# A change to a kernel

A Trainium2 kernel in raw Bass. Each change is traced through the code before it is run; then its result is given, and at the end why.

## The inputs

From the reference program:

~~~python
kernel_name = 'mk_seq_preln_d1_jaxref_r4_ef20d3'
_drawn_inputs = setup_inputs
def setup_inputs(seed: int=0):
    np.random.seed(seed)
    _w = jnp.asarray
    def _L0_attn_setup():
        import jax, jax.numpy as jnp
        import numpy as np
        B, L, DM, ED, N, R, K = (2, 256, 256, 512, 16, 64, 4)
        key = jax.random.key(seed)
        ks = jax.random.split(key, 8)
        s = 0.02
        x = jax.random.normal(ks[0], (B, L, DM), jnp.float32)
        in_proj_w = jax.random.normal(ks[1], (2 * ED, DM), jnp.float32) * s
        conv_w = jax.random.normal(ks[2], (ED, 1, K), jnp.float32) * 0.3
        x_proj_w = jax.random.normal(ks[3], (R + 2 * N, ED), jnp.float32) * s
        dt_proj_w = jax.random.normal(ks[4], (ED, R), jnp.float32) * R ** (-0.5)
        dt_proj_b = jax.random.uniform(ks[5], (ED,), jnp.float32, minval=-4.6, maxval=-2.3)
        A_log = jnp.log(jnp.tile(jnp.arange(1, N + 1, dtype=jnp.float32), (ED, 1)))
        D = jnp.ones((ED,), jnp.float32)
        out_proj_w = jax.random.normal(ks[6], (DM, ED), jnp.float32) * s
        return dict(x=x, in_proj_w=in_proj_w, conv_w=conv_w, x_proj_w=x_proj_w, dt_proj_w=dt_proj_w, dt_proj_b=dt_proj_b, A_log=A_log, D=D, out_proj_w=out_proj_w)
    _L0_attn_in = _L0_attn_setup()
    def _L0_ffn_setup():
        import jax, jax.numpy as jnp
        import numpy as np
        D_MODEL = 256
        EXPERT_DIM = 128
        N_EXPERTS = 8
        TOP_K = 2
        def _sq_relu(h):
            return jnp.square(jax.nn.relu(h))
        key = jax.random.key(seed)
        ks = jax.random.split(key, 6)
        s = 0.02
        x = jax.random.normal(ks[0], (2, 512, D_MODEL), dtype=jnp.float32)
        Ws1 = jax.random.normal(ks[1], (D_MODEL, EXPERT_DIM), dtype=jnp.float32) * s
        Ws2 = jax.random.normal(ks[2], (EXPERT_DIM, D_MODEL), dtype=jnp.float32) * s
        W1 = jax.random.normal(ks[3], (N_EXPERTS, D_MODEL, EXPERT_DIM), dtype=jnp.float32) * s
        W2 = jax.random.normal(ks[4], (N_EXPERTS, EXPERT_DIM, D_MODEL), dtype=jnp.float32) * s
        Wr = jax.random.normal(ks[5], (D_MODEL, N_EXPERTS), dtype=jnp.float32) * s
        return {'x': x, 'Ws1': Ws1, 'Ws2': Ws2, 'W1': W1, 'W2': W2, 'Wr': Wr}
    _L0_ffn_in = _L0_ffn_setup()
    _d = {'L0_attn_x': _L0_attn_in['x'], 'L0_attn_in_proj_w': _L0_attn_in['in_proj_w'], 'L0_attn_conv_w': _L0_attn_in['conv_w'], 'L0_attn_x_proj_w': _L0_attn_in['x_proj_w'], 'L0_attn_dt_proj_w': _L0_attn_in['dt_proj_w'], 'L0_attn_dt_proj_b': _L0_attn_in['dt_proj_b'], 'L0_attn_A_log': _L0_attn_in['A_log'], 'L0_attn_D': _L0_attn_in['D'], 'L0_attn_out_proj_w': _L0_attn_in['out_proj_w'], 'L0_ffn_Ws1': _L0_ffn_in['Ws1'], 'L0_ffn_Ws2': _L0_ffn_in['Ws2'], 'L0_ffn_W1': _L0_ffn_in['W1'], 'L0_ffn_W2': _L0_ffn_in['W2'], 'L0_ffn_Wr': _L0_ffn_in['Wr']}
    _x0 = _d['L0_attn_x']
    _d['L0_attn_x'] = jax.random.normal(jax.random.fold_in(jax.random.key(seed), 1), (8, 1024, 256), dtype=_x0.dtype)
    del _x0
    return _d
def setup_inputs(seed=0):
    import zlib
    import numpy as np
    out = dict(_drawn_inputs(seed))
    spreads = {'L0_attn_D': (1.0, 0.2)}
    factors = {}
    for name, (base, spread) in spreads.items():
        noise = np.random.default_rng([zlib.crc32(name.encode()), seed]).standard_normal(out[name].shape)
        drawn = base * np.exp(spread * noise) if base else spread * noise
        out[name] = jnp.asarray(drawn.astype(out[name].dtype))
    for name, factor in factors.items():
        out[name] = (out[name] * factor).astype(out[name].dtype)
    return out
~~~

## The kernel

This version passes the check below. Parts that the changes do not touch are left out, as marked.

~~~python
from contextlib import ExitStack
import concourse.bass as bass
from concourse import mybir
F32 = mybir.dt.float32
BF16 = mybir.dt.bfloat16
I32 = mybir.dt.int32
ALU = mybir.AluOpType
ACT = mybir.ActivationFunctionType
P = 128
CH = 512
EPS = 1e-5
HR = 3
LAG = 2
DR = 4
class Track:
    def __init__(self, sem, amount=1):
        self.sem, self.amount, self.names, self.at = sem, amount, {}, 0
        self.closed = False
    def mark(self, name):
        if name in self.names:
            if self.names[name] == 1:
                self.closed = True
                self.at = 0
            assert self.names[name] == self.at + 1, (name, self.names[name], self.at)
        else:
            assert not self.closed, name
            self.names[name] = self.at + 1
        self.at += 1
    def value(self, name, seq):
        if isinstance(seq, int) and seq < 0:
            return None
        return (seq * len(self.names) + self.names[name]) * self.amount
def mamba_moe(nc, x, in_wT, conv_w, x_wT, dt_wT, dt_b, A_log, D, out_wT, Ws1, Ws2, W1, W2, Wr, out):
    NB, L, DM = x.shape
    ED = out_wT.shape[0]
    N = A_log.shape[1]
    K = conv_w.shape[2]
    R = dt_wT.shape[0]
    F = Ws1.shape[1]
    NE = Wr.shape[1]
    G = ED // P
    KD = DM // P
    TB = CH // P
    HV = L // CH
    NQ = NB * HV
    FX = R + 2 * N
    NG2 = G // 2
    STEPS = NG2 * N
# ... lines 49 to 53 left out
    with ExitStack() as ctx:
        def sb(name, shape, dt=F32):
# ... lines 56 to 58 left out
        def sem(name):
            return ctx.enter_context(nc.semaphore(name))
        w_in = sb("w_in", [P, KD, 2 * ED])
        w_conv = sb("w_conv", [P, G, K])
        w_diag = sb("w_diag", [P, G, K, P])
        w_x = sb("w_x", [P, G, FX])
        w_dt = sb("w_dt", [FX, ED])
        b_dt = sb("b_dt", [P, G])
        a_log = sb("a_log", [P, G, N])
        a_neg = sb("a_neg", [P, G, N])
        d_skip = sb("d_skip", [P, G])
        w_out = sb("w_out", [P, G, DM])
        w_s1 = sb("w_s1", [P, KD, F])
        w_s2 = sb("w_s2", [P, DM])
        w_r = sb("w_r", [P, KD, NE])
        ident = sb("ident", [P, P])
        sel = sb("sel", [FX, N, P], BF16)
        mhalf = sb("mhalf", [P, TB])
        xt = sb("xt", [P, TB, DM])
# ... lines 78 to 81 left out
        xnT = sb("xnT", [P, KD, CH])
        xp = sb("xp", [P, G, K - 1 + CH])
        xc = [sb(f"xc{h}", [P, G, CH]) for h in range(HV)]
        gate = [sb(f"gate{h}", [P, TB, ED]) for h in range(HV)]
        delta = [sb(f"delta{h}", [P, G, CH]) for h in range(HV)]
        u = [sb(f"u{h}", [P, G, CH]) for h in range(HV)]
        dbc = sb("dbc", [FX, CH])
        xt_flat = xt[:, :, :].rearrange("p t d -> p (t d)")
        bc_r = xt_flat[0:FX, 0:CH]
        bc_hi = xt_flat[0:FX, CH:CH + CH // 2].bitcast(BF16)
        bc_mid = xt_flat[0:FX, CH + CH // 2:2 * CH].bitcast(BF16)
        bc3 = [sb(f"bc3_{h}", [FX, CH], BF16) for h in range(HV)]
        cb = sb("cb", [P, N, CH])
        bx = [sb(f"bx{i}", [P, 2, CH]) for i in range(2)]
# ... lines 96 to 98 left out
        ygT = sb("ygT", [P, G, CH])
# ... lines 100 to 105 left out
        x2n = ygT_flat[:, 0:TB * DM].rearrange("p (t d) -> p t d", t=TB)
        x2T = ygT_flat[:, TB * DM:TB * DM + KD * CH].rearrange("p (k t) -> p k t", k=KD)
        hT = ygT_flat[:, 0:CH]
        lg = sb("lg", [P, TB, NE])
        top8 = sb("top8", [P, TB, 8])
        gap = sb("gap", [P, TB])
        p_top = sb("p_top", [P, TB])
        is_top = sb("is_top", [P, TB, NE])
        prob = sb("prob", [P, NQ, TB, NE])
        any_p = sb("any_p", [P, 1])
        ones = sb("ones", [P, 1])
        flag = sb("flag", [1, 1], I32)
        Y = [pb("Y0"), pb("Y1")]
# ... lines 119 to 126 stand in the diff
            "bb": Track(sem("m_bb")), "da": Track(sem("m_da")), "bx": Track(sem("m_bx")),
            "sc": Track(sem("m_sc")), "hl": Track(sem("m_hl")), "hc": Track(sem("m_hc")),
# ... lines 129 to 134 stand in the diff
            "qa": Track(sem("q_a")), "ot": Track(sem("o_t")), "oa": Track(sem("o_a")),
            "ov": Track(sem("o_v")), "og": Track(sem("o_g")), "qo": Track(sem("q_o"), 16),
            "q2": Track(sem("q_x2"), 16),
            "ri": Track(sem("r_in"), 16), "ra": Track(sem("r_acc"), 16), "ro": Track(sem("r_out"), 16),
            "rt": Track(sem("r_t")), "rs": Track(sem("r_a")), "rv": Track(sem("r_v")),
        }
        where = {}
        queues = {}
        q = None
        s_carry = {"V": sem("carry_v"), "G": sem("carry_g"), "S": sem("carry_s")}
        def op(engine, make, after=(), done=None, r=0, carrier=False):
            if done:
                T[done[0]].mark((done[1], r % HV))
                where[done[1]] = T[done[0]]
            def run(e, b):
                for name, c in after:
                    track = where[name]
                    v = track.value((name, c % HV), b + c // HV)
                    if v is not None:
                        e.wait_ge(track.sem, v)
                        if engine == "S" and not isinstance(v, int):
                            e.sem_inc(s_carry[engine], 1)
                if carrier and engine != "S" and after and not isinstance(b, int):
                    e.sem_inc(s_carry[engine], 1)
                ins = make(e, b)
                if done:
                    ins.then_inc(T[done[0]].sem, T[done[0]].amount)
            q.setdefault(engine, []).append(run)
        deferred = []
        def later(f):
            deferred.append(f)
# ... lines 166 to 171 stand in the diff
            tv, tg = pre + "v", pre + "g"
            for t in range(TB):
                op("V", lambda e, b, t=t: e.bn_stats(stt[:, t, :], src[:, t, :]),
                   after=ready if t == 0 else (), done=(tv, f"{pre}_st{t}"), r=r)
            for t in range(TB):
                w = [(f"{pre}_st{t}", r)]
                if t == 0:
                    w.append((f"{pre}_ve", r - 1))
                op("V", lambda e, b, t=t: e.bn_aggr(mvt[:, t, :], stt[:, t, :]),
                   after=w, done=(tv, f"{pre}_mv{t}"), r=r, carrier=True)
            op("G", lambda e, b: e.tensor_scalar(vet[:, :], mvt[:, :, 1], EPS, None, ALU.add),
               after=[(f"{pre}_mv{TB - 1}", r), (f"{pre}_rstd", r - 1)], done=(tg, f"{pre}_ve"), r=r, carrier=True)
            op("G", lambda e, b: e.tensor_tensor(rt[:, :], vet[:, :], mhalf[:, :], ALU.pow),
               after=[(f"{pre}_ve", r), (f"{pre}_n{TB - 1}", r - 1)], done=(tg, f"{pre}_rstd"), r=r)
        def norm_apply(pre, r, src, dst, mvt, rt, freed):
            tv = pre + "v"
            for t in range(TB):
# ... lines 189 to 202 stand in the diff
        def prep_stats(r):
            norm_stats("p", r, xt, st, mv, ve, rstd, [("x", r)])
# ... lines 205 to 212 stand in the diff
                op("A", lambda e, b: e.activation(
                    halo, halo0[:, :, :], ACT.Copy),
                   after=[("cv3_mm", r - 1), ("halo", r - 1)], done=("pa", "halo"), r=r)
            else:
# ... lines 217 to 247 stand in the diff
               after=[("cv3", r)], done=("pa", "xc"), r=r)
        def gate_silu(r):
            h = r % HV
            op("A", lambda e, b: e.activation(gate[h][:, :, :], gate[h][:, :, :], ACT.Silu),
# ... lines 252 to 266 stand in the diff
               after=[("dbc", r), (f"cb{N // 4 - 1}", r - 2)], done=("pc", "c_out"), r=r)
            op("A", lambda e, b: e.activation(bc_hi[lo:hi, :], dbc[lo:hi, :], ACT.Copy),
# ... lines 269 to 289 stand in the diff
            if part == 0:
                op("A", lambda e, b: e.activation(u[h][:, :, :], u[h][:, :, :], ACT.Exp, scale=-1.0),
                   after=[(f"sp{G - 1}", r)], done=("pa", "se"), r=r)
# ... lines 293 to 306 stand in the diff
                later(lambda g=g: op("A", lambda e, b: e.activation(
                    xc[h][:, g, :], xc[h][:, g, :], ACT.Copy, scale=d_skip[:, g:g + 1]),
                    after=[(f"u{pair}", r), ("xw_mm", r)],
                    done=(ta, f"dxc{pair}" if g % 2 else f"dxc{pair}_"), r=r))
        def prep_cb(r, j):
            h = r % HV
            op("S", lambda e, b: e.dma_start(cb[:, 4 * j:4 * j + 4, :],
# ... lines 314 to 338 left out
        def main_exp(s, r):
            pair, n = divmod(s, N)
# ... lines 341 to 346 left out
        def main_bx(s, r):
            pair, n = divmod(s, N)
            h = r % HV
            op("V", lambda e, b: e.tensor_tensor(
                bx[s % 2][:, :, :], u[h][:, 2 * pair:2 * pair + 2, :],
                BB[s % 2][:, :].rearrange("p (o t) -> p o t", o=1).broadcast_to([P, 2, CH]), ALU.mult),
               after=[(f"bb{s}", r), after_step("sc", s, r, 2, "_1")] + ([(f"u{pair}", r)] if n == 0 else []),
               done=("bx", f"bx{s}"), r=r)
        def main_scan(s, r, g):
            h = r % HV
            first = 0.0 if h == 0 else hlast[:, s, g:g + 1]
            wait = [(f"da{s}_{g}", r)]
            if g == 0:
                wait += [(f"bx{s}", r), last_user("hc", s, r)]
                if h:
                    wait.append((f"hl{s}", r - 1))
            op("V", lambda e, b: e.tensor_tensor_scan(
                hs[ring(s, r)][:, g, :], DA[s % DR][g][:, :], bx[s % 2][:, g, :], first, ALU.mult, ALU.add),
               after=wait, done=("sc", f"sc{s}_{g}"), r=r)
        def main_keep(s, r):
            if r % HV == 0:
                op("V", lambda e, b: e.tensor_copy(hlast[:, s, :], hs[ring(s, r)][:, :, CH - 1]),
                   after=[(f"sc{s}_1", r)], done=("hl", f"hl{s}"), r=r)
        def main_times_c(s, r):
            n = s % N
            op("G", lambda e, b: e.tensor_tensor(
# ... lines 373 to 375 left out
               + ([(f"cb{n // 4}", r)] if s < N and n % 4 == 0 else []),
               done=("hc", f"hc{s}"), r=r)
        def y_at(t, g):
            return Y[t // 2][:, (t % 2) * 2 * P + g * P:(t % 2) * 2 * P + (g + 1) * P]
        def main_start(pair, r):
            h = r % HV
            for t in range(TB):
# ... lines 383 to 389 stand in the diff
                       after=w, done=("y0", f"dx{pair}") if t == TB - 1 and g else None, r=r)
        def main_sum(s, r):
            n = s % N
            for t in range(TB):
                for g in range(2):
                    op("T", lambda e, b, t=t, g=g: e.matmul(
                        y_at(t, g), hc[ring(s, r)][:, g, t * P:(t + 1) * P], ident[:, :], is_transpose=True,
# ... lines 397 to 399 left out
        def post_gate(r, pair):
            h = r % HV
            for k in range(2):
                part = gate[h][:, 2 * k:2 * k + 2, pair * 2 * P:(pair + 1) * 2 * P]
                op("V", lambda e, b, k=k, part=part: e.tensor_tensor(
                    part, part, Y[k][:, :].rearrange("p (t c) -> p t c", t=2), ALU.mult),
                   after=[(f"y{pair * N + N - 1}", r), ("gate", r)] if k == 0 else (),
# ... lines 407 to 455 stand in the diff
                   after=[("lg", r)] if t == 0 else (), done=("ov", f"top{t}"), r=r, carrier=True)
            op("V", lambda e, b: e.tensor_tensor(gap[:, :], top8[:, :, 1], top8[:, :, 0], ALU.subtract),
# ... lines 458 to 463 stand in the diff
               after=[("p_den", r)], done=("ov", "p_top"), r=r)
            op("V", lambda e, b: e.tensor_scalar(p_top[:, :], p_top[:, :], 1.0, None, ALU.is_ge),
               after=[("p_top", r)], done=("ov", "p_tr"), r=r)
            op("V", lambda e, b: e.tensor_tensor(
                is_top[:, :, :], lg[:, :, :], top8[:, :, 0:1].broadcast_to([P, TB, NE]), ALU.is_ge),
               done=("ov", "is_top"), r=r)
            op("V", lambda e, b: e.tensor_tensor(
                prob[:, chunk(b, r), :, :] if isinstance(b, int) else
                prob[:, bass.ds(chunk(b, r), 1), :, :].rearrange("p o t n -> p (o t) n"),
# ... lines 473 to 498 stand in the diff
        pq = sb("pq", [P, TB, NE])
# ... lines 500 to 525 stand in the diff
                        f(r2, *args)
            if s == N + LAG - 1:
                post_gate(r, 0)
            if s == STEPS - 1:
                flush()
        def half(r, prep, post, post2, load):
            for s in range(STEPS):
# ... lines 533 to 550 left out
                side(s, r, prep, post, post2, load)
        def alone(items, r):
            for s in range(STEPS):
                flush()
                for at, f, *args in items:
                    if at == s:
                        f(r, *args)
# ... lines 558 to 577 stand in the diff
            "p (e k f) -> p e k f", e=NE, k=KD)
        wr2 = cb[:, :, :].rearrange("p n t -> p (n t)")[:, NE * KD * F:NE * KD * F + NE * DM].rearrange(
            "p (e d) -> p e d", e=NE)
        PREV = -HV
        def routed():
            op("V", lambda e, b: e.tensor_copy(pq[:, :, :], prob[:, b, :, :] if isinstance(b, int) else
                                               prob[:, bass.ds(b, 1), :, :].rearrange("p o t n -> p (o t) n")),
# ... lines 585 to 611 left out
                    op("V", lambda e, b, t=t, x_=x_: e.scalar_tensor_tensor(
                        out=x1[:, t, :], in0=Y[t // 2][:, (t % 2) * DM:(t % 2 + 1) * DM],
                        scalar=pq[:, t, x_:x_ + 1], in1=x1[:, t, :], op0=ALU.mult, op1=ALU.add),
                       after=([("r_pq", 0), ("r_acc", 0)] if x_ == 0 and t == 0 else []) +
                       [(f"r_y{x_}_mm{t // 2}", 0)] + ([(f"r_acc{x_ - 1}_{t}", 0)] if x_ else []),
                       done=("rv", f"r_acc{x_}_{t}"))
# ... lines 618 to 634 left out
        def run_routed(e, name):
            e.wait_ge(s_f, 3)
            some = e.value_load(flag[0:1, 0:1], min_val=0, max_val=1)
            with e.If(some > 0):
                if name == "S":
                    e.wait_ge(T["qo"].sem, 16 * NQ)
                    e.wait_ge(T["q2"].sem, 16 * NQ)
                    e.wait_ge(T["hc"].sem, STEPS * NQ)
# ... lines 643 to 651 left out
                if name == "S":
                    e.wait_ge(T["ro"].sem, 16 * NQ)
        def run(e, name):
            for f in first.get(name, ()):
                f(e, 0)
            with e.Fori(1, NB - 1) as b:
                for f in middle.get(name, ()):
                    f(e, b)
# ... lines 660 to 682 stand in the diff
            e.wait_ge(T["q2"].sem, 16 * NQ)
# ... lines 684 to 714 stand in the diff
            e.tensor_reduce(any_p[:, :], prob[:, :, :, :].rearrange("p q t n -> p (q t n)"),
                            mybir.AxisListType.X, ALU.max).then_inc(s_f, 1)
            e.wait_ge(s_f, 2)
            e.tensor_scalar(flag[:, :], PA[0:1, 0:1], 1.0, None, ALU.min).then_inc(s_f, 1)
# ... lines 719 to 735 stand in the diff
            run_routed(e, "T")
_INS = [("x", "L0_attn_x", None), ("in_wT", "L0_attn_in_proj_w", (1, 0)), ("conv_w", "L0_attn_conv_w", None),
        ("x_wT", "L0_attn_x_proj_w", (1, 0)), ("dt_wT", "L0_attn_dt_proj_w", (1, 0)),
        ("dt_b", "L0_attn_dt_proj_b", None), ("A_log", "L0_attn_A_log", None), ("D", "L0_attn_D", None),
        ("out_wT", "L0_attn_out_proj_w", (1, 0)), ("Ws1", "L0_ffn_Ws1", None), ("Ws2", "L0_ffn_Ws2", None),
        ("W1", "L0_ffn_W1", None), ("W2", "L0_ffn_W2", None), ("Wr", "L0_ffn_Wr", None)]
def kernel(**inputs):
# ... lines 743 to 753 left out
    shape = inputs["L0_attn_x"].shape
# ... lines 755 to 758 left out
~~~

## The check

Each version is built for the chip and then run in the instruction-level simulator with its race detector on. The run must end, and the outputs must be finite and agree with the reference within bounds. A version can fail by a data race, a semaphore race, a deadlock, NaN or inf, wrong values, a read of memory that it has not written, or a refusal by the build. The simulator fills memory that was never written with NaN and refuses most reads of bytes that still belong to an earlier tile. The race detector takes semaphore waits and drains, with what follows from them, as order. Queue order serves between TensorE's matmuls and transposes, except in the row-tile case below; on another engine it does not order a compute instruction's write after an earlier compute instruction's read, whatever the distance. It also counts as data races, when nothing orders them, two engines on one PSUM bank and 32-partition quadrant, reads included; two matmuls from different row tiles of one tiling mode into one bank and quadrant; and two Pool instructions in which different Q7 cores both read or both write the same 16 partitions, the cores being counted from each operand's start partition. A wait on an engine's compute instruction covers its earlier compute instructions. Most reads of SBUF or PSUM bytes last written under another tensor's name are refused, padding included.

## Change 1, to the kernel above

~~~diff
--- before.py
+++ after.py
@@ -119,8 +119,10 @@
         BB = [pb("BB0"), pb("BB1")]
         DA = [[pb("DA0"), pb("DA1")]] + [[sb(f"da{i}_{g}", [P, CH]) for g in range(2)] for i in range(1, DR)]
         PA, PB = pb("PA"), pb("PB")
+        s_win = sem("s_win")
         s_w = sem("s_w")
         s_g = sem("s_g")
+        s_sel = sem("s_sel")
         s_v0 = sem("s_v0")
         s_a0 = sem("s_a0")
         T = {
@@ -129,6 +131,7 @@
             "y": Track(sem("m_y")), "y0": Track(sem("m_y0")), "yg": Track(sem("m_yg")),
             "px": Track(sem("p_x"), 16), "pt": Track(sem("p_t")), "pv": Track(sem("p_v")),
             "pa": Track(sem("p_a")), "pg": Track(sem("p_g")),
+            "zt": Track(sem("z_t")), "za": Track(sem("z_a")),
             "pv2": Track(sem("p_v2")), "pa2": Track(sem("p_a2")),
             "pc": Track(sem("p_c"), 16), "cb": Track(sem("p_cb"), 16),
             "qx": Track(sem("q_x"), 16), "qt": Track(sem("q_t")), "qv": Track(sem("q_v")),
@@ -166,6 +169,19 @@
         def flush():
             while deferred:
                 deferred.pop(0)()
+        THROUGH_PA = ["p_trc0", "p_trc1"] + [f"xp{g}" for g in range(G)] + [f"cv{g}" for g in range(G)] + \
+            ["dbc"] + [f"sp{g}" for g in range(G)] + [f"z{t}" for t in range(TB)]
+        THROUGH_PB = [f"yt{g}" for g in range(G)] + ["x1_0", "x1_1", "o_trc0", "o_trc1", "lg", "hr", "o0", "o1"]
+        wide = {"PA": None, "PB": None}
+        def bank_of(which, name, r):
+            through, bank = (THROUGH_PA, PA) if which == "PA" else (THROUGH_PB, PB)
+            i = through.index(name)
+            if wide[which]:
+                n = len(wide[which])
+                if i >= n:
+                    return wide[which][i % n], [(through[i - n], r)]
+                return wide[which][i], [(f"bx{STEPS - 1}", r), (through[-1], r - 1)] if which == "PB" else []
+            return bank, [(through[i - 1], r) if i else (through[-1], r - 1)]
         def chunk(b, r):
             return b * HV + r
         def norm_stats(pre, r, src, stt, mvt, vet, rt, ready):
@@ -189,14 +205,15 @@
                 op("V", lambda e, b, t=t: e.tensor_scalar(
                     dst[:, t, :], src[:, t, :], mvt[:, t, 0:1], rt[:, t:t + 1], ALU.subtract, ALU.mult),
                    after=([(f"{pre}_rstd", r)] + freed) if t == 0 else (), done=(tv, f"{pre}_n{t}"), r=r)
-        def transposed(pre, k, r, src, dst, bank, freed, bank_free):
+        def transposed(pre, k, r, src, dst, which, freed):
+            bank, free = bank_of(which, f"{pre}_trc{k}", r)
             for t in range(TB):
                 op("T", lambda e, b, t=t: e.transpose(
                     bank[:, t * P:(t + 1) * P], src[:, t, k * P:(k + 1) * P], ident[:, :]),
-                   after=[(f"{pre}_n{t}", r)] + (bank_free if t == 0 else []),
+                   after=[(f"{pre}_n{t}", r)] + (free if t == 0 else []),
                    done=(pre + "t", f"{pre}_tr{k}") if t == TB - 1 else None, r=r)
             later(lambda: op("A", lambda e, b: e.activation(dst[:, k, :], bank[:, :], ACT.Copy),
-               after=[(f"{pre}_tr{k}", r)] + freed, done=(pre + "a", f"{pre}_trc{k}"), r=r))
+                             after=[(f"{pre}_tr{k}", r)] + freed, done=(pre + "a", f"{pre}_trc{k}"), r=r))
         def prep_load(r):
             op("S", lambda e, b: e.dma_start(xt[:, :, :], x_v[chunk(b, r)]),
                after=[("b_lo", r - 1), ("b_mid0", r - 1)], done=("px", "x"), r=r, carrier=True)
@@ -205,8 +222,7 @@
         def prep_norm(r):
             norm_apply("p", r, xt, xt, mv, rstd, [])
         def prep_transpose(r, k):
-            bank_free = [("z3", r - 1)] if k == 0 else [("p_trc0", r)]
-            transposed("p", k, r, xt, xnT, PA, [("z3_mm", r - 1)], bank_free)
+            transposed("p", k, r, xt, xnT, "PA", [("z3_mm", r - 1)])
         def prep_halo(r):
             halo = xp[:, :, 0:K - 1]
             if r % HV == 0:
@@ -217,31 +233,34 @@
                 op("A", lambda e, b: e.activation(halo, xp[:, :, CH:CH + K - 1], ACT.Copy),
                    after=[("cv3_mm", r - 1), ("xp3", r - 1)], done=("pa", "halo"), r=r)
         def prep_in(r, g):
+            bank, free = bank_of("PA", f"xp{g}", r)
             for k in range(KD):
-                op("T", lambda e, b, k=k: e.matmul(PA[:, :], w_in[:, k, g * P:(g + 1) * P], xnT[:, k, :],
+                op("T", lambda e, b, k=k: e.matmul(bank[:, :], w_in[:, k, g * P:(g + 1) * P], xnT[:, k, :],
                                                    start=(k == 0), stop=(k == KD - 1)),
-                   after=[("p_trc1" if g == 0 else f"xp{g - 1}", r)] if k == 0 else (),
+                   after=[("p_trc1", r)] + free if k == 0 else (),
                    done=("pt", f"xp{g}_mm") if k == KD - 1 else None, r=r)
-            later(lambda: op("A", lambda e, b: e.activation(xp[:, g, K - 1:], PA[:, :], ACT.Copy),
-               after=[(f"xp{g}_mm", r), ("halo", r)], done=("pa", f"xp{g}"), r=r))
+            later(lambda: op("A", lambda e, b: e.activation(xp[:, g, K - 1:], bank[:, :], ACT.Copy),
+                             after=[(f"xp{g}_mm", r), ("halo", r)], done=("pa", f"xp{g}"), r=r))
         def prep_z(r, t):
+            bank, free = bank_of("PA", f"z{t}", r)
             for k in range(KD):
                 op("T", lambda e, b, k=k: e.matmul(
-                    PA[:, :], xnT[:, k, t * P:(t + 1) * P], w_in[:, k, ED:2 * ED],
+                    bank[:, :], xnT[:, k, t * P:(t + 1) * P], w_in[:, k, ED:2 * ED],
                     start=(k == 0), stop=(k == KD - 1)),
-                   after=[(f"sp{G - 1}" if t == 0 else f"z{t - 1}", r)] if k == 0 else (),
-                   done=("pt", f"z{t}_mm") if k == KD - 1 else None, r=r)
-            later(lambda: op("A", lambda e, b: e.activation(gate[r % HV][:, t, :], PA[:, :], ACT.Copy),
-               after=[(f"z{t}_mm", r), ("yt3_mm", r - 2)], done=("pa", f"z{t}"), r=r))
+                   after=free if k == 0 else (),
+                   done=("zt", f"z{t}_mm") if k == KD - 1 else None, r=r)
+            later(lambda: op("A", lambda e, b: e.activation(gate[r % HV][:, t, :], bank[:, :], ACT.Copy),
+                             after=[(f"z{t}_mm", r), ("yt3_mm", r - 2)], done=("za", f"z{t}"), r=r))
         def prep_conv(r, g, part):
+            bank, free = bank_of("PA", f"cv{g}", r)
             for k in range(part * K // 2, (part + 1) * K // 2):
-                op("T", lambda e, b, k=k: e.matmul(PA[:, :], w_diag[:, g, k, :], xp[:, g, k:k + CH],
+                op("T", lambda e, b, k=k: e.matmul(bank[:, :], w_diag[:, g, k, :], xp[:, g, k:k + CH],
                                                    start=(k == 0), stop=(k == K - 1)),
-                   after=[(f"xp{G - 1}" if g == 0 else f"cv{g - 1}", r)] if k == 0 else (),
+                   after=[(f"xp{g}", r)] + free if k == 0 else (),
                    done=("pt", f"cv{g}_mm") if k == K - 1 else None, r=r)
             if part:
-                later(lambda: op("A", lambda e, b: e.activation(xc[r % HV][:, g, :], PA[:, :], ACT.Copy),
-                   after=[(f"cv{g}_mm", r), ("dx1", r - 2)], done=("pa", f"cv{g}"), r=r))
+                later(lambda: op("A", lambda e, b: e.activation(xc[r % HV][:, g, :], bank[:, :], ACT.Copy),
+                                 after=[(f"cv{g}_mm", r), ("dx1", r - 2)], done=("pa", f"cv{g}"), r=r))
         def prep_silu(r):
             h = r % HV
             op("A", lambda e, b: e.activation(xc[h][:, :, :], xc[h][:, :, :], ACT.Silu),
@@ -252,15 +271,17 @@
                after=[("z3", r)], done=("pa2", "gate"), r=r)
         def prep_x_mm(r, part):
             h = r % HV
+            bank, free = bank_of("PA", "dbc", r)
             for g in range(part * G // 2, (part + 1) * G // 2):
-                op("T", lambda e, b, g=g: e.matmul(PA[0:FX, :], w_x[:, g, :], xc[h][:, g, :],
+                op("T", lambda e, b, g=g: e.matmul(bank[0:FX, :], w_x[:, g, :], xc[h][:, g, :],
                                                    start=(g == 0), stop=(g == G - 1)),
-                   after=[("xc", r), (f"cv{G - 1}", r)] if g == 0 else (),
+                   after=[("xc", r)] + free if g == 0 else (),
                    done=("pt", "xw_mm") if g == G - 1 else None, r=r)
-        def prep_x(r):
-            h = r % HV
-            lo, hi = FX - 2 * N, FX
-            op("A", lambda e, b: e.activation(dbc[:, :], PA[0:FX, :], ACT.Copy),
+        lo, hi = FX - 2 * N, FX
+        def prep_x_out(r):
+            h = r % HV
+            bank, _ = bank_of("PA", "dbc", r)
+            op("A", lambda e, b: e.activation(dbc[:, :], bank[0:FX, :], ACT.Copy),
                after=[("xw_mm", r), ("dt3_mm", r - 1), ("b_r", r - 1), ("c_out", r - 1)],
                done=("pa", "dbc"), r=r)
             op("S", lambda e, b: e.dma_start(c_dram[h], dbc[R + N:FX, :]),
@@ -269,21 +290,27 @@
                after=[("dbc", r), ("p_tr1", r)], done=("pa", "b_hi"), r=r)
             op("A", lambda e, b: e.activation(bc3[h][0:32, :], dbc[lo:hi, :], ACT.Copy),
                after=[(f"bb{STEPS - 1}", r - 2)], done=("pa", "b_hi0"), r=r)
+        def prep_b_rest(r):
             op("V", lambda e, b: e.tensor_tensor(bc_r[lo:hi, :], dbc[lo:hi, :], bc_hi[lo:hi, :], ALU.subtract),
                after=[("b_hi", r), ("b_mid0", r - 1)], done=("pv", "b_r"), r=r)
+        def prep_b_mid(r):
+            h = r % HV
             op("A", lambda e, b: e.activation(bc_mid[lo:hi, :], bc_r[lo:hi, :], ACT.Copy),
                after=[("b_r", r)], done=("pa", "b_mid"), r=r)
             op("A", lambda e, b: e.activation(bc3[h][32:64, :], bc_r[lo:hi, :], ACT.Copy),
                after=(), done=("pa", "b_mid0"), r=r)
+        def prep_b_low(r):
+            h = r % HV
             op("V", lambda e, b: e.tensor_tensor(bc3[h][lo:hi, :], bc_r[lo:hi, :], bc_mid[lo:hi, :], ALU.subtract),
                after=[("b_mid", r), (f"bb{STEPS - 1}", r - 2)], done=("pv", "b_lo"), r=r)
         def prep_dt(r, g):
             h = r % HV
-            op("T", lambda e, b: e.matmul(PA[:, :], w_dt[:, g * P:(g + 1) * P], dbc[:, :], start=True, stop=True),
-               after=[("dbc" if g == 0 else f"sp{g - 1}", r)], done=("pt", f"dt{g}_mm"), r=r)
-            op("A", lambda e, b: e.activation(delta[h][:, g, :], PA[:, :], ACT.Identity, bias=b_dt[:, g:g + 1]),
+            bank, free = bank_of("PA", f"sp{g}", r)
+            op("T", lambda e, b: e.matmul(bank[:, :], w_dt[:, g * P:(g + 1) * P], dbc[:, :], start=True, stop=True),
+               after=[("dbc", r)] + free, done=("pt", f"dt{g}_mm"), r=r)
+            op("A", lambda e, b: e.activation(delta[h][:, g, :], bank[:, :], ACT.Identity, bias=b_dt[:, g:g + 1]),
                after=[(f"dt{g}_mm", r), (f"da{STEPS - 1}_1", r - 2), ("u1", r - 2)], done=("pa", f"dt{g}"), r=r)
-            op("A", lambda e, b: e.activation(u[h][:, g, :], PA[:, :], ACT.Abs, bias=b_dt[:, g:g + 1]),
+            op("A", lambda e, b: e.activation(u[h][:, g, :], bank[:, :], ACT.Abs, bias=b_dt[:, g:g + 1]),
                after=[(f"bx{STEPS - 1}", r - 2)], done=("pa", f"sp{g}"), r=r)
         def prep_softplus(r, part):
             h = r % HV
@@ -293,14 +320,18 @@
             else:
                 op("A", lambda e, b: e.activation(u[h][:, :, :], u[h][:, :, :], ACT.Ln, bias=1.0),
                    after=[("se", r)], done=("pa", "sl"), r=r)
-        def prep_products(r, pair):
+        def prep_delta(r, pair):
             h = r % HV
             pr = slice(2 * pair, 2 * pair + 2)
-            tv, ta = ("pv2", "pa2") if pair else ("pv", "pa")
+            tv = "pv2" if pair else "pv"
             op("V", lambda e, b: e.scalar_tensor_tensor(
                 out=delta[h][:, pr, :], in0=delta[h][:, pr, :], scalar=0.0, in1=u[h][:, pr, :],
                 op0=ALU.max, op1=ALU.add),
                after=[("sl", r)], done=(tv, f"delta{pair}"), r=r)
+        def prep_u(r, pair):
+            h = r % HV
+            pr = slice(2 * pair, 2 * pair + 2)
+            tv, ta = ("pv2", "pa2") if pair else ("pv", "pa")
             op("V", lambda e, b: e.tensor_tensor(u[h][:, pr, :], delta[h][:, pr, :], xc[h][:, pr, :], ALU.mult),
                after=[(f"delta{pair}", r), ("xc", r)], done=(tv, f"u{pair}"), r=r)
             for g in (2 * pair, 2 * pair + 1):
@@ -383,7 +414,7 @@
                 for g in range(2):
                     w = []
                     if t == 0 and g == 0:
-                        w = [("yg0", r) if pair else ("yg1", r - 1), (f"dxc{pair}", r)]
+                        w = [("yg0", r) if pair else ("yg1", r - 1), (f"dxc{pair}", r), ("z3", r)]
                     op("T", lambda e, b, t=t, g=g: e.matmul(
                         y_at(t, g), xc[h][:, 2 * pair + g, t * P:(t + 1) * P], ident[:, :], is_transpose=True,
                         start=(t % 2 == 0 and g == 0), stop=False, skip_group_check=True),
@@ -407,49 +438,51 @@
                    done=("yg", f"yg{pair}" if k else f"yg{pair}_"), r=r)
         def post_back(r, g):
             h = r % HV
+            bank, free = bank_of("PB", f"yt{g}", r)
             for t in range(TB):
-                op("T", lambda e, b, t=t: e.transpose(PB[:, t * P:(t + 1) * P], gate[h][:, t, g * P:(g + 1) * P],
+                op("T", lambda e, b, t=t: e.transpose(bank[:, t * P:(t + 1) * P], gate[h][:, t, g * P:(g + 1) * P],
                                                       ident[:, :]),
-                   after=[("yg0", r), ("yg1", r), (f"yt{g - 1}", r) if g else ("o1", r - 1)] if t == 0 else (),
+                   after=[("yg0", r), ("yg1", r)] + free if t == 0 else (),
                    done=("qt", f"yt{g}_mm") if t == TB - 1 else None, r=r)
-            later(lambda: op("A", lambda e, b: e.activation(ygT[:, g, :], PB[:, :], ACT.Copy),
+            later(lambda: op("A", lambda e, b: e.activation(ygT[:, g, :], bank[:, :], ACT.Copy),
                after=[(f"yt{g}_mm", r), ("x2_out", r - 1), ("o1_mm", r - 1)], done=("qa", f"yt{g}"), r=r))
         def post_load(r):
             op("S", lambda e, b: e.dma_start(x1[:, :, :], x_v[chunk(b, r)]),
                after=[("o", r - 1)], done=("qx", "xr"), r=r, carrier=True)
         def post_out(r, t):
             k, t2 = divmod(t, 2)
+            bank, free = bank_of("PB", f"x1_{k}", r)
             for g in range(G):
-                w = []
-                if t2 == 0 and g == 0:
-                    w = [("yt3", r)] + ([("x1_0", r)] if k else [])
+                w = [("yt3", r)] + free if t2 == 0 and g == 0 else []
                 op("T", lambda e, b, g=g: e.matmul(
-                    PB[:, t2 * DM:(t2 + 1) * DM], ygT[:, g, t * P:(t + 1) * P], w_out[:, g, :],
+                    bank[:, t2 * DM:(t2 + 1) * DM], ygT[:, g, t * P:(t + 1) * P], w_out[:, g, :],
                     start=(g == 0), stop=(g == G - 1)),
                    after=w, done=("qt", f"op{k}_mm") if t2 == 1 and g == G - 1 else None, r=r)
             if t2:
-                op("V", lambda e, b: e.tensor_tensor(
+                later(lambda: op("V", lambda e, b: e.tensor_tensor(
                     x1[:, 2 * k:2 * k + 2, :], x1[:, 2 * k:2 * k + 2, :],
-                    PB[:, :].rearrange("p (t d) -> p t d", t=2), ALU.add),
-                   after=[(f"op{k}_mm", r), ("xr", r)], done=("qv", f"x1_{k}"), r=r)
+                    bank[:, :].rearrange("p (t d) -> p t d", t=2), ALU.add),
+                    after=[(f"op{k}_mm", r), ("xr", r)], done=("qv", f"x1_{k}"), r=r))
         def post_stats(r):
             norm_stats("o", r, x1, st2, mv2, ve2, rstd2, [("x1_1", r)])
         def post_norm(r):
             norm_apply("o", r, x1, x2n, mv2, rstd2, [("o_tr1", r - 1)])
         def post_transpose(r, k):
-            bank_free = [("x1_1", r)] if k == 0 else [("o_trc0", r)]
-            transposed("o", k, r, x2n, x2T, PB, [("h_mm", r - 1), ("x2_out", r - 1)], bank_free)
+            transposed("o", k, r, x2n, x2T, "PB", [("h_mm", r - 1), ("x2_out", r - 1)])
         def post_route(r):
             op("S", lambda e, b: e.dma_start(x2_dram[chunk(b, r)], x2T[:, :, :]),
                after=[("o_trc1", r)], done=("q2", "x2_out"), r=r, carrier=True)
+            bank, free = bank_of("PB", "lg", r)
             for t in range(TB):
                 for k in range(KD):
                     op("T", lambda e, b, t=t, k=k: e.matmul(
-                        PB[:, t * NE:(t + 1) * NE], x2T[:, k, t * P:(t + 1) * P], w_r[:, k, :],
+                        bank[:, t * NE:(t + 1) * NE], x2T[:, k, t * P:(t + 1) * P], w_r[:, k, :],
                         start=(k == 0), stop=(k == KD - 1)),
-                       after=[("o_trc1", r)] if t == 0 and k == 0 else (),
+                       after=[("o_trc1", r)] + free if t == 0 and k == 0 else (),
                        done=("ot", "lg_mm") if t == TB - 1 and k == KD - 1 else None, r=r)
-            op("V", lambda e, b: e.tensor_copy(lg[:, :, :], PB[:, 0:TB * NE].rearrange("p (t n) -> p t n", t=TB)),
+        def post_top(r):
+            bank, _ = bank_of("PB", "lg", r)
+            op("V", lambda e, b: e.tensor_copy(lg[:, :, :], bank[:, 0:TB * NE].rearrange("p (t n) -> p t n", t=TB)),
                after=[("lg_mm", r), ("prob", r - 1)], done=("ov", "lg"), r=r)
             for t in range(TB):
                 op("V", lambda e, b, t=t: e.max(top8[:, t, :], lg[:, t, :]),
@@ -458,6 +491,7 @@
                after=[(f"top{TB - 1}", r)], done=("ov", "gap"), r=r)
             op("A", lambda e, b: e.activation(gap[:, :], gap[:, :], ACT.Exp),
                after=[("gap", r)], done=("oa", "gap_e"), r=r)
+        def post_prob(r):
             op("V", lambda e, b: e.tensor_scalar(p_top[:, :], gap[:, :], 1.0, None, ALU.add),
                after=[("gap_e", r)], done=("ov", "p_den"), r=r)
             op("V", lambda e, b: e.reciprocal(p_top[:, :], p_top[:, :]),
@@ -473,26 +507,28 @@
                 is_top[:, :, :], p_top[:, :].rearrange("p (t o) -> p t o", o=1).broadcast_to([P, TB, NE]), ALU.mult),
                after=[("is_top", r)], done=("ov", "prob"), r=r)
         def post_hidden(r):
+            bank, free = bank_of("PB", "hr", r)
             for k in range(KD):
-                op("T", lambda e, b, k=k: e.matmul(PB[:, :], w_s1[:, k, :], x2T[:, k, :],
+                op("T", lambda e, b, k=k: e.matmul(bank[:, :], w_s1[:, k, :], x2T[:, k, :],
                                                    start=(k == 0), stop=(k == KD - 1)),
-                   after=[("lg", r)] if k == 0 else (),
+                   after=free if k == 0 else (),
                    done=("ot", "h_mm") if k == KD - 1 else None, r=r)
-            op("A", lambda e, b: e.activation(hT[:, :], PB[:, :], ACT.Relu),
-               after=[("h_mm", r), ("o1_mm", r - 1)], done=("oa", "hr"), r=r)
-            op("A", lambda e, b: e.activation(hT[:, :], hT[:, :], ACT.Square),
-               after=[("hr", r)], done=("oa", "h"), r=r)
+            later(lambda: op("A", lambda e, b: e.activation(hT[:, :], bank[:, :], ACT.Relu),
+                             after=[("h_mm", r), ("o1_mm", r - 1)], done=("oa", "hr"), r=r))
+            later(lambda: op("A", lambda e, b: e.activation(hT[:, :], hT[:, :], ACT.Square),
+                             after=[("hr", r)], done=("oa", "h"), r=r))
         def post_shared(r, k):
+            bank, free = bank_of("PB", f"o{k}", r)
             for t2 in range(2):
                 t = 2 * k + t2
                 op("T", lambda e, b, t=t, t2=t2: e.matmul(
-                    PB[:, t2 * DM:(t2 + 1) * DM], hT[:, t * P:(t + 1) * P], w_s2[:, :], start=True, stop=True),
-                   after=[("o0" if k else "h", r)] if t2 == 0 else (),
+                    bank[:, t2 * DM:(t2 + 1) * DM], hT[:, t * P:(t + 1) * P], w_s2[:, :], start=True, stop=True),
+                   after=[("h", r)] + free if t2 == 0 else (),
                    done=("ot", f"o{k}_mm") if t2 else None, r=r)
-            op("V", lambda e, b: e.tensor_tensor(
+            later(lambda: op("V", lambda e, b: e.tensor_tensor(
                 x1[:, 2 * k:2 * k + 2, :], x1[:, 2 * k:2 * k + 2, :],
-                PB[:, :].rearrange("p (t d) -> p t d", t=2), ALU.add),
-               after=[(f"o{k}_mm", r)], done=("ov", f"o{k}"), r=r)
+                bank[:, :].rearrange("p (t d) -> p t d", t=2), ALU.add),
+                after=[(f"o{k}_mm", r)], done=("ov", f"o{k}"), r=r))
         def post_store(r):
             op("S", lambda e, b: e.dma_start(out_v[chunk(b, r)], x1[:, :, :]),
                after=[("o1", r)], done=("qo", "o"), r=r, carrier=True)
@@ -500,26 +536,79 @@
         s_f = sem("s_f")
         s_rw = sem("s_rw")
         halo0 = sb("halo0", [P, G, K - 1])
-        NEXT2 = [(22, prep_load), (30, prep_stats)]
+        loads = [
+            (w_conv[:, :, :], conv_w.rearrange("(g p) o k -> p g (o k)", p=P)),
+            (a_log[:, :, :], A_log.rearrange("(g p) n -> p g n", p=P)),
+            (w_x[:, :, :], x_wT.rearrange("(g p) f -> p g f", p=P)),
+            (w_dt[0:R, :], dt_wT),
+            (b_dt[:, :], dt_b.rearrange("(g p) -> p g", p=P)),
+            (d_skip[:, :], D.rearrange("(g p) -> p g", p=P)),
+            (w_out[:, :, :], out_wT.rearrange("(g p) d -> p g d", p=P)),
+            (w_s1[:, :, :], Ws1.rearrange("(k p) f -> p k f", p=P)),
+            (w_s2[:, :], Ws2),
+            (w_r[:, :, :], Wr.rearrange("(k p) e -> p k e", p=P)),
+        ]
+        def start_loads():
+            def run(e, b):
+                e.dma_start(w_in[:, :, :], in_wT.rearrange("(k p) e -> p k e", p=P)).then_inc(s_win, 16)
+                for dst, src in loads:
+                    e.dma_start(dst, src, allow_slow_non_contiguous=len(dst.shape) == 2).then_inc(s_w, 16)
+            q["S"].append(run)
+        def start_selector():
+            def run(e, b):
+                e.memset(sel[:, :, :], 0.0).then_inc(s_sel, 1)
+                for j in range(3):
+                    e.wait_ge(s_sel, 1 + j)
+                    e.affine_select(out=sel[:, :, :], in_=sel[:, :, :], compare_op=ALU.not_equal, fill=1.0,
+                                    base=-32 * j, pattern=[[-1, N], [0, P]], channel_multiplier=1).then_inc(s_sel, 1)
+            q["G"].append(run)
+        def start_diagonals(r):
+            def scalar(e, b):
+                e.wait_ge(s_w, 16 * len(loads))
+                e.activation(a_neg[:, :, :], a_log[:, :, :], ACT.Exp).then_inc(s_a0, 1)
+            def vector(e, b):
+                e.wait_ge(s_w, 16 * len(loads))
+                e.memset(w_dt[R:FX, :], 0.0).then_inc(s_v0, 1)
+                e.memset(ones[:, :], 1.0).then_inc(s_v0, 1)
+                for g in range(G):
+                    for k in range(K):
+                        e.tensor_scalar(w_diag[:, g, k, :], ident[:, :], w_conv[:, g, k:k + 1], None,
+                                        ALU.mult).then_inc(s_v0, 1)
+                e.wait_ge(s_a0, 1)
+                e.tensor_scalar(a_neg[:, :, :], a_neg[:, :, :], -1.0, None, ALU.mult).then_inc(s_v0, 1)
+            q["A"].append(scalar)
+            q["V"].append(vector)
+        def start_in_wait(r):
+            q["T"].append(lambda e, b: e.wait_ge(s_win, 16))
+        def start_wait(r):
+            def run(e, b):
+                e.wait_ge(s_w, 16 * len(loads))
+                e.wait_ge(s_v0, G * K + 3)
+                e.wait_ge(s_sel, 4)
+            q["T"].append(run)
+            q["A"].append(run)
+        NEXT2 = [(24, prep_load), (30, prep_stats)]
         PREP = [(0, prep_halo), (0, prep_norm), (1, prep_transpose, 0), (2, prep_transpose, 1)]
         PREP += [(3 + g, prep_in, g) for g in range(G)]
         PREP += [(7 + i, prep_conv, i // 2, i % 2) for i in range(2 * G)]
-        PREP += [(15, prep_silu), (18, prep_x_mm, 0), (19, prep_x_mm, 1), (19, prep_x)]
+        PREP += [(15, prep_silu), (17, prep_x_mm, 0), (18, prep_x_mm, 1), (19, prep_x_out), (20, prep_b_rest),
+                 (21, prep_b_mid), (22, prep_b_low)]
         PREP += [(20 + g, prep_dt, g) for g in range(G)]
-        PREP += [(24, prep_softplus, 0), (25, prep_softplus, 1), (26, prep_products, 0)]
-        PREP += [(24 + t, prep_z, t) for t in range(TB)]
+        PREP += [(24, prep_softplus, 0), (25, prep_softplus, 1), (26, prep_delta, 0), (27, prep_u, 0)]
         PREP += [(25 + 2 * j, prep_cb, j) for j in range(N // 4)]
         PREP.sort(key=lambda item: item[0])
-        OWN = [(4, prep_products, 1), (15, gate_silu)]
-        POST = [(1, post_gate, 1), (4, post_load)]
-        POST += [(2 + g, post_back, g) for g in range(G)]
-        POST += [(15, post_out, 0), (16, post_out, 1), (17, post_out, 2), (20, post_out, 3), (21, post_stats),
-                 (25, post_norm), (28, post_transpose, 0), (29, post_transpose, 1), (30, post_route),
-                 (31, post_hidden)]
-        POST2 = [(0, post_shared, 0), (0, post_shared, 1), (1, post_store)]
+        Z = [(24 + t, prep_z, t) for t in range(TB)]
+        OWN = [(6, prep_delta, 1), (9, prep_u, 1), (15, gate_silu)]
+        POST = [(1, post_gate, 1), (8, post_load)]
+        POST += [(4 + g, post_back, g) for g in range(G)]
+        POST += [(15, post_out, 0), (16, post_out, 1), (19, post_out, 2), (22, post_out, 3), (24, post_stats),
+                 (27, post_norm), (28, post_transpose, 0), (29, post_transpose, 1), (30, post_route),
+                 (31, post_top)]
+        POST2 = [(0, post_hidden), (1, post_prob), (1, post_shared, 0), (2, post_shared, 1),
+                 (4, post_store)]
         def side(s, r, prep, post, post2, load):
             flush()
-            for items, r2, wanted in ((POST2, r - 2, post2), (POST, r - 1, post), (PREP, r + 1, prep),
+            for items, r2, wanted in ((POST2, r - 2, post2), (POST, r - 1, post), (PREP, r + 1, prep), (Z, r + 1, prep),
                                       (OWN, r, True), (NEXT2, r + 2, load)):
                 for at, f, *args in items:
                     if wanted and at == s:
@@ -558,20 +647,26 @@
             flush()
         def prologue():
             prep_load(0)
+            start_loads()
             prep_stats(0)
-            alone(PREP, 0)
+            start_selector()
+            wide["PA"] = [PA, PB, Y[0], Y[1]]
+            alone(PREP + [(0, start_diagonals), (3, start_in_wait), (6, start_wait)], 0)
             prep_load(1)
-            prep_stats(1)
             main_bcast(0, 0)
             main_bcast(1, 0)
             for s in range(DR - 1):
                 main_exp(s, 0)
             main_bx(0, 0)
+            alone(Z, 0)
+            prep_stats(1)
+            wide["PA"] = None
         def epilogue():
             m = HV - 1
             alone(POST2, m - 1)
             for s in range(STEPS - LAG, STEPS):
                 main_sum(s, m)
+            wide["PB"] = [PB, PA, BB[0], BB[1]]
             alone(POST, m)
             alone(POST2, m)
         wr1 = cb[:, :, :].rearrange("p n t -> p (n t)")[:, 0:NE * KD * F].rearrange(
@@ -660,23 +755,8 @@
             for f in last.get(name, ()):
                 f(e, NB - 1)
         block = ctx.enter_context(nc.Block())
-        loads = [
-            (w_in[:, :, :], in_wT.rearrange("(k p) e -> p k e", p=P)),
-            (w_conv[:, :, :], conv_w.rearrange("(g p) o k -> p g (o k)", p=P)),
-            (w_x[:, :, :], x_wT.rearrange("(g p) f -> p g f", p=P)),
-            (w_dt[0:R, :], dt_wT),
-            (b_dt[:, :], dt_b.rearrange("(g p) -> p g", p=P)),
-            (a_log[:, :, :], A_log.rearrange("(g p) n -> p g n", p=P)),
-            (d_skip[:, :], D.rearrange("(g p) -> p g", p=P)),
-            (w_out[:, :, :], out_wT.rearrange("(g p) d -> p g d", p=P)),
-            (w_s1[:, :, :], Ws1.rearrange("(k p) f -> p k f", p=P)),
-            (w_s2[:, :], Ws2),
-            (w_r[:, :, :], Wr.rearrange("(k p) e -> p k e", p=P)),
-        ]
         @block.sync
         def _(e):
-            for dst, src in loads:
-                e.dma_start(dst, src, allow_slow_non_contiguous=len(dst.shape) == 2).then_inc(s_w, 16)
             run(e, "S")
             run_routed(e, "S")
             e.wait_ge(T["qo"].sem, 16 * NQ)
@@ -684,31 +764,15 @@
         @block.gpsimd
         def _(e):
             e.memset(ident[:, :], 0.0).then_inc(s_g, 1)
-            e.memset(sel[:, :, :], 0.0).then_inc(s_g, 1)
             e.memset(halo0[:, :, :], 0.0).then_inc(s_g, 1)
             e.memset(mhalf[:, :], -0.5).then_inc(s_g, 1)
-            e.wait_ge(s_g, 4)
+            e.wait_ge(s_g, 3)
             e.affine_select(out=ident[:, :], in_=ident[:, :], compare_op=ALU.not_equal, fill=1.0, base=0,
                             pattern=[[-1, P]], channel_multiplier=1).then_inc(s_g, 1)
-            for j in range(3):
-                if j:
-                    e.wait_ge(s_g, 5 + j)
-                e.affine_select(out=sel[:, :, :], in_=sel[:, :, :], compare_op=ALU.not_equal, fill=1.0,
-                                base=-32 * j, pattern=[[-1, N], [0, P]], channel_multiplier=1).then_inc(s_g, 1)
-            e.wait_ge(s_g, 8)
             run(e, "G")
         @block.vector
         def _(e):
-            e.wait_ge(s_g, 8)
-            e.wait_ge(s_w, 16 * len(loads))
-            e.memset(w_dt[R:FX, :], 0.0).then_inc(s_v0, 1)
-            for g in range(G):
-                for k in range(K):
-                    e.tensor_scalar(w_diag[:, g, k, :], ident[:, :], w_conv[:, g, k:k + 1], None,
-                                    ALU.mult).then_inc(s_v0, 1)
-            e.wait_ge(s_a0, 1)
-            e.tensor_scalar(a_neg[:, :, :], a_neg[:, :, :], -1.0, None, ALU.mult).then_inc(s_v0, 1)
-            e.memset(ones[:, :], 1.0).then_inc(s_v0, 1)
+            e.wait_ge(s_g, 4)
             run(e, "V")
             last_prob = T["ov"].value(("prob", 1), NB - 1)
             e.wait_ge(T["ov"].sem, last_prob)
@@ -719,17 +783,12 @@
             run_routed(e, "V")
         @block.scalar
         def _(e):
-            e.wait_ge(s_g, 8)
-            e.wait_ge(s_w, 16 * len(loads))
-            e.activation(a_neg[:, :, :], a_log[:, :, :], ACT.Exp).then_inc(s_a0, 1)
-            e.wait_ge(s_v0, G * K + 2)
+            e.wait_ge(s_g, 4)
             run(e, "A")
             run_routed(e, "A")
         @block.tensor
         def _(e):
-            e.wait_ge(s_g, 8)
-            e.wait_ge(s_w, 16 * len(loads))
-            e.wait_ge(s_v0, G * K + 1)
+            e.wait_ge(s_g, 4)
             run(e, "T")
             e.wait_ge(s_f, 1)
             e.matmul(PA[0:1, 0:1], any_p[:, :], ones[:, :], start=True, stop=True).then_inc(s_f, 1)
~~~

### Trace

1. Hunks in order.
- New semaphores `s_win`, `s_sel`; tracks `zt`, `za`.
- `bank_of` with `THROUGH_PA` (15+4 names), `THROUGH_PB` (12 names) and the `wide` bank lists.
- `transposed`, `prep_in`, `prep_z`, `prep_conv`, `prep_x_mm`, `prep_dt` take their bank from it; z moves to `zt`/`za`.
- `prep_x` is split into `prep_x_out`, `prep_b_rest`, `prep_b_mid`, `prep_b_low`; products into `prep_delta` and `prep_u`.
- `main_start` gains a `z3` wait.
- `post_*` use PB through `bank_of`; several evacuations become deferred; route and hidden are split.
- Loads, selector, diagonals and setup waits move into the prologue queues; schedules are retimed.
- Prologue goes wide on PA, PB, Y0, Y1; epilogue on PB, PA, BB0, BB1.
- The engine blocks lose their waits on `s_w`, `s_v0` and the selector.

2. Bank rotation, prologue. Indices: p_trc0 0→PA, p_trc1 1→PB, xp0 2→Y0, xp1 3→Y1, xp2 4→PA after p_trc0, xp3 5→PB after p_trc1, cv0 6→Y0 after xp0, up to cv3 9→Y1. dbc is 10→PA after xp2's successor on PA? Index 6 is cv0, bank 6%4=2=Y0; index 10%4=2 is Y0 too.

3. Correction to step 2: dbc uses Y0 after cv0. Then sp0 11→Y1 after cv3? Index 7 is cv1 on Y1, cv2 8→PA, cv3 9→PB, so sp0 waits cv1, sp1 12→PA waits cv2, sp2 13→PB waits cv3, sp3 14→Y0 waits dbc. z0 15→Y1 waits sp0, z1 PA, z2 PB, z3 Y0. Every reuse waits for the ScalarE reader four names back. Closed by `[(through[i - n], r)]`.

4. Leaving wide mode. `main_start` starts Y0 with `("z3", r)`, and z3 on ScalarE is after z0..z2, so Y0 and Y1 are free. For r=1, p_trc0 on PA waits `(through[-1], r - 1)`, which is z3. PB's first post use waits `yg0`, `yg1`, which follow the y matmuls behind that z3 wait. Closed.

5. Epilogue. yt0 PB, yt1 PA, yt2 BB0, yt3 BB1 wait `bx31` and o1 of r-1. BB0 and BB1 are last read by the bx products. PA's last reader was z3, already waited for by TensorE in `main_start`. x1_0 PB waits yt0, lg 8→PB waits x1_0, hr 9→PA waits x1_1's bank mate: index 5 is x1_1 on PA, correct. o0 10→BB0 waits o_trc0, o1 BB1 waits o_trc1. The flag matmul on PA comes after TensorE waited `h`. Closed.

6. Track order. Does any name on a track come in another order in the prologue than in a half? pa: halo, p_trc, xp, cv, xc, dbc, b_hi, b_hi0, then dt and b_mid in sorted order, se, sl, dxc0; `PREP` is one sorted list in both. z has left pt and pa, so running Z late in the prologue leaves them alone. pv: st, mv, n, b_r, b_lo, delta0, u0, then st of the next chunk. ot: o_tr0, o_tr1, lg_mm, h_mm, o0_mm, o1_mm. ov: stats, n, lg, top, gap, p_den to prob, o0, o1. oa: o_trc0, o_trc1, gap_e, hr, h. All keep one cycle.

7. Post buffers. In a half, POST2 of r-2 ends at step 4 with the store; `post_load` at 8 waits `("o", r - 1)`. `post_back` at 4 has evacuations waiting `x2_out` and `o1_mm` of r-1, which protect hT and x2T. Closed.

8. Setup counts. VectorE's `s_v0`: 2 memsets, 16 diagonals, 1 negation = 19 = `G * K + 3`. `s_sel`: 1+3 = 4. `s_g`: three memsets and ident = 4, waited for by VectorE, ScalarE and TensorE. VectorE's `s_a0` wait is met by the ScalarE Exp, which sits before ScalarE's own `s_v0` wait, so there is no cycle. `q["G"]`, `q["V"]`, `q["A"]`, `q["T"]` all have entries before the appends: `prep_halo` fills A at step 0, the transposes fill T at 1.

9. Where do the waits land in the TensorE queue? `alone` does `for at, f, *args in items: if at == s`, in list order. The list is `PREP + [(0, start_diagonals), (3, start_in_wait), (6, start_wait)]`, and PREP was sorted before the append. At s=6: `prep_in` 3, then `start_wait`; the first conv is at s=7, so w_diag is guarded. ScalarE gets its wait there too, before b_dt and a_neg are used. VectorE waits for `s_w` in `vector` before w_conv.

10. At s=3: PREP holds `(3, prep_in, 0)`, which comes first in the list; `start_in_wait` is at the tail. So TensorE's queue reads: p_tr0 transposes, p_tr1 transposes, xp0 matmul k=0, xp0 matmul k=1, then `e.wait_ge(s_win, 16)`, then xp1 at s=4. The two xp0 matmuls read `w_in[:, k, 0:128]` before the wait on the DMA that writes w_in.

11. Does another path order that DMA before xp0? xp0 waits only for `("p_trc1", 0)`; its own `free` is empty because index 2 is below 4 and the track is PA. p_trc1 runs on ScalarE behind `scalar`, which waits `s_w >= 16 * len(loads)` = 160. Those ten DMAs are issued after w_in on the sync queue, but w_in increments `s_win`, not `s_w`. The Trainium skill's DMA page says completion is not FIFO per issuing engine. The x load is on `px`, again separate. The old block's `e.wait_ge(s_w, 16 * len(loads))` on TensorE, which included w_in, was removed, and nobody else waits for `s_win`.

12. Could it instead show as NaN? w_in is 1 MiB, issued ahead of the ten loads that ScalarE waits for, so its bytes have most likely landed when xp0 runs. The values would then be right, and what remains is the unordered pair: DMA write of w_in against the TensorE read.

13. Ranking. Banks, tracks, counts and buffers close. The one fault is the missing order between the w_in load and the two xp0 matmuls, present in the program on every schedule. The forecast is a data race on w_in. The remaining doubt is whether the detector grants order through later DMAs of the same queue.

Verdict before the run: it fails with a data race (chance of passing: 17 in 100).

### Result

The version passed the check.

## Why change 1 passed

A near version failed with a data race:

~~~text
RaceCondition: Serialization hazard (Pool instruction with Q7 core 4 reading SBUF partitions 64-79 then Pool instruction with Q7 core 0 reading SBUF partitions 64-79): the earlier instruction is Pool instruction #40 and engine Pool is only synchronized with Pool instructions through #37 when the current instruction issues; two Q7 cores both reading, or both writing, the same 16 SBUF partitions at the same time can corrupt data and hang the Pool engine (seen on trn2 hardware). Make the Pool engine wait for the earlier instruction's completion before it issues the current one.
Earlier instruction:
[cut]
~~~

From that version to this one:

~~~diff
--- before.py
+++ after.py
@@ -292,6 +292,6 @@
                after=[(f"bb{STEPS - 1}", r - 2)], done=("pa", "b_hi0"), r=r)
         def prep_b_rest(r):
-            op("G", lambda e, b: e.tensor_tensor(bc_r[lo:hi, :], dbc[lo:hi, :], bc_hi[lo:hi, :], ALU.subtract),
-               after=[("b_hi", r), ("b_mid0", r - 1)], done=("pg", "b_r"), r=r)
+            op("V", lambda e, b: e.tensor_tensor(bc_r[lo:hi, :], dbc[lo:hi, :], bc_hi[lo:hi, :], ALU.subtract),
+               after=[("b_hi", r), ("b_mid0", r - 1)], done=("pv", "b_r"), r=r)
         def prep_b_mid(r):
             h = r % HV
@@ -302,6 +302,6 @@
         def prep_b_low(r):
             h = r % HV
-            op("G", lambda e, b: e.tensor_tensor(bc3[h][lo:hi, :], bc_r[lo:hi, :], bc_mid[lo:hi, :], ALU.subtract),
-               after=[("b_mid", r), (f"bb{STEPS - 1}", r - 2)], done=("pg", "b_lo"), r=r)
+            op("V", lambda e, b: e.tensor_tensor(bc3[h][lo:hi, :], bc_r[lo:hi, :], bc_mid[lo:hi, :], ALU.subtract),
+               after=[("b_mid", r), (f"bb{STEPS - 1}", r - 2)], done=("pv", "b_lo"), r=r)
         def prep_dt(r, g):
             h = r % HV
~~~

The easiest place to break was the bf16 split of B. `prep_b_rest` and `prep_b_low` work on `[lo:hi, :]`. With `R = 64` and `N = 16`, `FX` is 96, so the range is partitions 64 to 95. A Pool instruction counts its cores from the operand's start, so there core 0 would read 64 to 79, while core 4 reads them in a Pool instruction on all 128 partitions.

The near version issued both subtractions with `op("G", ...)`. Its message shows that pair: core 4, then core 0, on 64-79, with instruction #40 not waited for (synchronized only through #37). The message does not name the operations; likely the second is `b_r` or `b_lo`, and the first a full-width multiply such as `hc`. The waits `("b_hi", r)` and `("b_mid0", r - 1)` name ScalarE work, which does not cover that Pool instruction. Here `op("V", ...)` with `done=("pv", "b_r")` keeps the work off Pool.

The other risk is `w_in`. `xp0` waits for `p_trc1`, and ScalarE reaches that only after `e.wait_ge(s_w, 16 * len(loads))`. The ten loads are issued on sync after the `w_in` load. By the DMA page each SDMA engine's increment lands only after that engine's earlier writes; `w_in` and the 128-partition loads among the ten use the same 16 engines, so the wait on their full count likely supplies the order.

The trace in hindsight. Step 11 went wrong. It found the path `p_trc1`, ScalarE, `s_w >= 160`, then rejected it with the DMA page's statement that completion is not FIFO per issuing engine. That statement's case on the page is a later k = 1 DMA after a k = 16 one. Here `w_in` and the 128-partition loads behind it on sync use the same 16 engines, so the wait on the ten later loads likely covers `w_in`. Step 13 mentioned this doubt and gave it too little weight.

Step 10 is right that `start_in_wait` comes after `xp0`'s two matmuls. So the order rests on the wait for the ten later loads, not on the one for `s_win` (not run on a chip).

No step looked at the engine and start partition of `prep_b_rest` and `prep_b_low`, the place the near version broke. Step 2's "cv3 9→Y1" and "dbc is 10→PA" were false: index 9 is PB and index 10 is Y0. Step 2 itself moved `dbc` to Y0, and step 3 put `cv3` on PB. The other bank indices recount correctly. Step 1's "route and hidden are split" is half false: `post_route` is split into `post_route`, `post_top` and `post_prob`, but `post_hidden` stays one function, with its evacuations deferred.

To carry over. When setup waits move into scheduled queues, judge a DMA order by the engines used: by the DMA page a later HWDGE (sync or scalar) DMA's full count on the same queue shows an earlier DMA's writes landed only on the SDMA engines that the later one uses too, so there a k = 1 DMA says nothing of a k = 16 DMA's other 15. When small operations are split out, check that none runs on Pool from a nonzero start partition beside full-width Pool work without a wait.
